# A change to a kernel

A Trainium2 kernel in raw Bass. Each change is traced through the code before it is run; then its result is given, and at the end why.

## The inputs

From the reference program:

~~~python
kernel_name = 'mk_gnn_resnorm_d4_gnn_r8_68a773'
~~~

The reference program's inputs, by name, type and shape:

~~~text
x: float32 [6250, 128]
src: int32 [106250]
dst: int32 [106250]
edge_type_8: int32 [106250]
edge_weight: float32 [106250]
L0_gnn_coef1: float32 [8, 4]
L0_gnn_bases1: float32 [4, 128, 128]
L0_gnn_loopw1: float32 [128, 128]
L0_gnn_bias1: float32 [128]
L0_gnn_coef2: float32 [8, 4]
L0_gnn_bases2: float32 [4, 128, 128]
L0_gnn_loopw2: float32 [128, 128]
L0_gnn_bias2: float32 [128]
L0_gnn_coef3: float32 [8, 4]
L0_gnn_bases3: float32 [4, 128, 128]
L0_gnn_loopw3: float32 [128, 128]
L0_gnn_bias3: float32 [128]
L1_gnn_W: float32 [128, 256]
L1_gnn_b: float32 [128]
L2_gnn_w1: float32 [8, 128, 128]
L2_gnn_sl1: float32 [128, 128]
L2_gnn_b1: float32 [128]
L2_gnn_w2: float32 [8, 128, 128]
L2_gnn_sl2: float32 [128, 128]
L2_gnn_b2: float32 [128]
L3_gnn_W: float32 [128, 256]
L3_gnn_b: float32 [128]
~~~

## The kernel

This version passes the check below. Parts that the changes do not touch are left out, as marked.

~~~python
import concourse.bass as bass
from concourse import mybir
from contextlib import ExitStack
F32 = mybir.dt.float32
BF16 = mybir.dt.bfloat16
I32 = mybir.dt.int32
ALU = mybir.AluOpType
ACT = mybir.ActivationFunctionType
AX = mybir.AxisListType
DVE = mybir.EngineType.DVE
D = 128
N_NODES = 6250
N_EDGES = 106250
N_RELS = 8
N_BASES = 4
WIN = 16
KEYS = WIN * N_RELS
HALF = 8
RING = 2 * HALF
BLOCKS = 8
BLOCK = 104
TILES = BLOCKS * BLOCK
TURNS = TILES // RING
QUAD = 4
QUADS = TURNS // QUAD
CHUNK = 512
SUB = CHUNK // D
CHUNKS = -(-N_NODES // CHUNK)
NP = CHUNKS * CHUNK
LAST = N_NODES - (CHUNKS - 1) * CHUNK
LAG = 4
SHORT_LAG = 2
PARTS = 3
MAX_PASSES = -(-N_NODES // WIN)
FAR = 100000.0
EPS = 1e-5
BLOCKS_OF = NP // D
assert LAST <= D
SPAN = 4
OCTS = D // SPAN
LOWS = -(-N_NODES // OCTS)
COLS = OCTS * LOWS
PER_OCT = 2675
OCT_SHIFT = 19
assert all(n * PER_OCT >> OCT_SHIFT == n // LOWS for n in range(N_NODES))
WINDOWS = NP // SPAN
LANES = WINDOWS // D
STEP = 16
STEPS = TILES * D // STEP
STEP_COLS = STEPS // D
REACH = D // STEP
MAX_SLICES = STEPS // REACH
WHOLE = STEPS - REACH + 1
WEIGHTS_FROM = 4
WEIGHT_BLOCKS = -(-TILES // D)
WEIGHT_ROUNDS = [(0, 4), (4, WEIGHT_BLOCKS)]
assert WHOLE * STEP >= N_EDGES
FILLS = WINDOWS // 2
HALVES = FILLS // 4
LIST_ROUNDS = 12
ROUND_GROUPS = [(t, first, min(first + 4, LANES)) for t in (1, 0, 2) for first in range(0, LANES, 4)]
assert len(ROUND_GROUPS) == LIST_ROUNDS
DST_BLOCKS = -(-N_NODES // D)
PIECE = 448
RANGES = [(0, 4), (4, 8), (8, 12), (12, 14)]
PIECES = RANGES[-1][1]
WIDE = 4 * PIECE
assert PIECES * PIECE == COLS == DST_BLOCKS * D
A_TILES = len(RANGES) * DST_BLOCKS
A_BUFS = 4
N_BUFS = 7
assert A_TILES % A_BUFS == A_TILES % N_BUFS == 0
RANGE_CHUNKS = [[c for c in range(CHUNKS) if a * PIECE < min((c + 1) * CHUNK, COLS) <= b * PIECE] for a, b in RANGES]
STEP_AT = {(r + 1, 4 + 10 * n): c + 1 for r, chunks in enumerate(RANGE_CHUNKS) for n, c in enumerate(chunks)}
NATURAL = KEYS + LOWS
REL, MEAN = "relational", "mean"
LAYERS = [
    dict(kind=REL, src="x", lin=0, add=("x",), norm=False, fills=None),
    dict(kind=REL, src="h", lin=1, add=("h",), norm=False, fills=(0, 0)),
    dict(kind=REL, src="h", lin=2, add=("h", "x"), norm=True, fills=(0, 1)),
    dict(kind=MEAN, mean=0, weighted=True, norm=True),
    dict(kind=REL, src="x", lin=3, add=(), norm=False, fills=(1, 0)),
    dict(kind=REL, src="h", lin=4, add=("x",), norm=True, fills=(1, 1)),
    dict(kind=MEAN, mean=1, weighted=False, norm=True),
]
REL_BEFORE = [sum(x["kind"] == REL for x in LAYERS[:n]) for n in range(len(LAYERS) + 1)]
MEAN_BEFORE = [sum(x["kind"] == MEAN for x in LAYERS[:n]) for n in range(len(LAYERS) + 1)]
NORM_BEFORE = [sum(x["norm"] for x in LAYERS[:n]) for n in range(len(LAYERS) + 1)]
KEPT_BEFORE = [sum(not x["norm"] for x in LAYERS[:n]) for n in range(len(LAYERS) + 1)]
def stored(l):
    return LAYERS[l]["kind"] == MEAN or not LAYERS[l]["norm"]
def chunk_loop(eng, step):
    with eng.Fori(0, CHUNKS // 4) as i:
        for j in range(4):
            step(i * 4 + j, j, i)
    for c in range(CHUNKS // 4 * 4, CHUNKS):
        step(c, c % 4, c // 4)
def edge_passes(eng, P, more, before, turn, opened=None, moved=None):
    with eng.If(more > 0):
        with eng.Fori(0, more) as p:
            if opened:
                opened(p)
            with eng.Fori(0, TURNS) as i:
                turn(i, eng.snap(P * (before * TURNS) + p * TURNS + i))
            if moved:
                moved(p)
def edge_chunks(nc, eng, P, more, before, turn, round_end, step, last, lag):
    def rounds(c):
        start = eng.value_load(round_end[0:1, bass.ds(c, 1)], min_val=0, max_val=TURNS)
        end = eng.value_load(round_end[0:1, bass.ds(c + 1, 1)], min_val=0, max_val=TURNS)
        with eng.If(start < end):
            with eng.Fori(0, end - start) as n:
                i = nc.s_assert_within(start + n, min_val=0, max_val=TURNS - 1,
                                       skip_runtime_bounds_check_because="rounds before end, which is TURNS at most")
                turn(i, eng.snap(P * (before * TURNS) + more * TURNS + i))
        return end
    for c in range(lag):
        step(c, c % 2, c // 2, rounds(c))
    with eng.Fori(lag // 2, CHUNKS // 2) as n:
        for j in range(2):
            step(n * 2 + j, j, n, rounds(n * 2 + j))
    step(CHUNKS - 1, 0, CHUNKS // 2, rounds(CHUNKS - 1))
    for c in range(CHUNKS, last):
        step(c, c % 2, c // 2, None)
def extra_slices(eng, more_slices, run, after=None):
    with eng.If(more_slices > 0):
        with eng.Fori(0, more_slices) as p:
            run(p)
        if after:
            after()
def is_chunk(c):
    return type(c) is not int or 0 <= c < CHUNKS
def range_of(c):
    return [c in chunks for chunks in RANGE_CHUNKS].index(True)
def blocks_of(c):
    return -(-LAST // D) if type(c) is int and c == CHUNKS - 1 else SUB
def held(c):
    return bass.ds(c * CHUNK, blocks_of(c) * D)
def cols(c):
    return bass.ds(c * CHUNK, CHUNK)
def build(nc, x, x_cols, src, src_cols, dst, etype, weight_cols, coefs, bases, loops, rel_ws, mean_ws, biases, mean_biases, out):
    with ExitStack() as ctx:
        def sb(name, shape, dt=F32):
            return ctx.enter_context(nc.sbuf_tensor(name, shape, dt))
        def bank(name):
            return ctx.enter_context(nc.psum_tensor(name, [128, 512], F32))
        def sem(name):
            return ctx.enter_context(nc.semaphore(name))
        tables = [nc.dram_tensor(f"h_table{n}", (NP, D), F32, kind="Internal").ap() for n in range(2)]
        edge_rows = nc.dram_tensor("edge_rows", (STEPS + 1, 3 * D), F32, kind="Internal").ap()
        weight_flat = nc.dram_tensor("weight_flat", (TILES * D,), F32, kind="Internal").ap()
        adjacency, adjacency_more = ([nc.dram_tensor(name + of, (NP * COLS,), dt, kind="Internal").ap()
                                      for of, dt in (("_w", F32), ("_n", BF16))] for name in ("adjacency", "adjacency_more"))
        xT = sb("xT", [D, NP])
        hT = sb("hT", [D, NP])
# ... lines 156 to 172 left out
        def pairs(at, first, n, many):
            return [at[:, first + f * 2 * n:first + (f + 1) * 2 * n].rearrange("p (w n) -> p w n", w=2) for f in range(many)]
        low_hots = pairs(scratch, 0, LOWS, 4) + pairs(spare, 0, LOWS, 4)
        row_hots = pairs(scratch, 8 * LOWS, D, 4) + pairs(spare, 8 * LOWS, D, 1) + pairs(scratch, kept_from, D, 3)
# ... lines 177 to 192 left out
        passes = sb("passes", [1, 2], I32)
        round_end = sb("round_end", [1, CHUNKS + 1], I32)
        tile_i = sb("tile_i", [BLOCK, BLOCKS], I32)
        tile_round = sb("tile_round", [BLOCK, BLOCKS])
# ... lines 197 to 206 left out
        above = sb("above", [D, D])
        counts = sb("counts", [D, LANES])
        through = sb("through", [D, LANES])
        begin = sb("begin", [D, LANES])
# ... lines 211 to 250 left out
        assert sum(blocks for _, blocks in part_homes) >= 2 * DST_BLOCKS
        def x_part(k, n, end):
            at = k * DST_BLOCKS + n
            for home, blocks in part_homes:
                if at < blocks:
                    return home[:, at * D:(at + end - n) * D]
                at -= blocks
        def part_groups():
            cuts, at = {0, 4, DST_BLOCKS}, 0
            for _, blocks in part_homes:
                at += blocks
                cuts |= {at - k * DST_BLOCKS for k in range(2)}
            cuts = sorted(n for n in cuts if 0 <= n <= DST_BLOCKS)
            return list(zip(cuts, cuts[1:]))
        PART_GROUPS = part_groups()
# ... lines 266 to 272 left out
        SUM = [bank("sum0"), bank("sum1")]
        MIXED = bank("mixed")
        MSG = [MIXED[:, h * HALF * WIN:(h + 1) * HALF * WIN] for h in range(2)]
        LIN = [bank("lin0"), bank("lin1")]
        IOTA = bank("iota_ps")
        AGG = bank("agg")
        FILL = [AGG, bank("fill1")]
        SEAM = [MIXED, FILL[1]]
        DENSE = SUM + SEAM
        OWN = IOTA
# ... lines 283 to 330 left out
        X_LOADS = ((0, 3), (3, 6), (6, 9), (9, CHUNKS))
        def dma_before(l, j):
            return sum(stored(n) for n in range(l)) * len(range(j, CHUNKS, 2))
        OPENED = 16
        GATHER_PASS = 16 * TURNS
        def count(P, p, layers_before, i):
            return P * (layers_before * TURNS) + p * TURNS + i
        rows_from = [x] + [tables[(l - 1) % 2] for l in range(1, len(LAYERS))]
        def apart(eng):
            eng.sem_inc(waits_passed, 1)
        def store(eng, l, c, j):
            eng.wait_ge(rows_ready, c + (l * CHUNKS + 5))
            if 1 < l < len(LAYERS) - 1 and type(c) is int and c == CHUNKS - 1:
                eng.dma_start(tables[l % 2][c * CHUNK:c * CHUNK + D, :], rows[:, j, 0, :]).then_inc(rows_dma[j], 16)
            elif l < len(LAYERS) - 1:
                eng.dma_start(tables[l % 2][cols(c), :].rearrange("(k p) d -> p k d", p=D),
                              rows[:, j, :, :]).then_inc(rows_dma[j], 16)
            elif type(c) is int and c == CHUNKS - 1:
                eng.dma_start(out[c * CHUNK:N_NODES, :], rows[0:LAST, j, 0, :]).then_inc(rows_dma[j], 16)
            else:
                eng.dma_start(out[cols(c), :].rearrange("(k p) d -> p k d", p=D),
                              rows[:, j, :, :]).then_inc(rows_dma[j], 16)
        def slices_of(eng):
            eng.wait_ge(slices_set, 1)
            return eng.value_load(slices[0:1, 1:2], min_val=0, max_val=MAX_SLICES - 1)
        @block.sync
        def _(sp):
# ... lines 358 to 364 left out
            P = sp.value_load(passes[0:1, 0:1], min_val=1, max_val=MAX_PASSES)
            def reaching(flat, first, end):
                return bass.AP(tensor=flat.tensor, offset=flat.offset + first * STEP, ap=[[STEP, end - first], [1, D]])
            def table_part(n):
                def part_of(rows_of, parts, k):
                    return rows_of * k // parts, rows_of * (k + 1) // parts
                first, end = part_of(STEPS + 1, QUADS, n)
                sp.dma_start(edge_rows[first:end, 0:D].bitcast(I32), reaching(src, first, end)).then_inc(edges_out, 16)
                first, end = part_of(WHOLE, QUADS, n)
                sp.dma_start(edge_rows[first:end, D:2 * D].bitcast(I32), reaching(dst, first, end)).then_inc(edges_out, 16)
                if n >= WEIGHTS_FROM:
                    sp.wait_ge(weights_out, 32)
                    first, end = part_of(WHOLE, QUADS - WEIGHTS_FROM, n - WEIGHTS_FROM)
                    sp.dma_start(edge_rows[first:end, 2 * D:3 * D], reaching(weight_flat, first, end)).then_inc(edges_out, 16)
            def lay_table():
                more = sp.value_load(passes[0:1, 1:2], min_val=0, max_val=MAX_PASSES - 1)
                for n in range(QUADS):
                    sp.wait_ge(summed[3], sp.snap(more * TURNS + (n * QUAD + QUAD)))
                    apart(sp)
                    table_part(n)
            def load_adjacency(m, matrix, B, pass_of):
# ... lines 386 to 389 left out
                T = sp.snap(pass_of * A_TILES)
# ... lines 391 to 401 left out
            for l, layer in enumerate(LAYERS):
# ... lines 403 to 409 left out
                for h in range(2):
                    sp.wait_ge(messaged[h], sp.snap(P * (REL_BEFORE[l] * TURNS) + 1))
                    apart(sp)
                def restored():
                    if m == 0:
                        sp.wait_ge(list_turned, (more_slices + 2) * LIST_ROUNDS)
                        apart(sp)
# ... lines 417 to 423 left out
        def _(pool):
# ... lines 425 to 437 left out
            nc.gpsimd.iota(chunk_end[:, :], [[CHUNK, CHUNKS]], base=CHUNK, channel_multiplier=0,
                           allow_small_or_imprecise_dtypes=True).then_inc(consts_set, 1)
            nc.gpsimd.memset(round_end[:, 0:1], 0).then_inc(consts_set, 1)
            nc.gpsimd.iota(lane[:, :], [[0, 1]], base=0, channel_multiplier=1,
                           allow_small_or_imprecise_dtypes=True).then_inc(lanes_set, 1)
# ... lines 443 to 448 left out
            P = pool.value_load(passes[0:1, 0:1], min_val=1, max_val=MAX_PASSES)
            more = pool.value_load(passes[0:1, 1:2], min_val=0, max_val=MAX_PASSES - 1)
            def gather_lists():
                for g in range(LANES):
                    nc.gpsimd.indirect_dma_start(
                        out=landed_f[:, g, :, :].rearrange("p t e -> p (t e)"), out_offset=None, in_=edge_rows,
                        in_offset=bass.IndirectOffsetOnAxis(ap=at_i[:, g:g + 1], axis=0)).then_inc(lists_in, 16)
            def gather_again(n, built, passed):
                pool.wait_ge(at_set, pool.snap(n + 1))
# ... lines 458 to 472 left out
            for l, layer in enumerate(LAYERS):
# ... lines 474 to 479 left out
                    def restored():
                        if m == 0:
                            gather_again(more_slices + 1, more_slices + 1, more_slices)
# ... lines 483 to 485 left out
                with pool.Fori(0, P) as p:
# ... lines 487 to 500 left out
                    with pool.If(p < more):
                        pool.wait_ge(summed[3], count(P, p, r, TURNS) + 1)
                        apart(pool)
                        for h in range(2):
# ... lines 505 to 511 left out
        def _(act):
# ... lines 513 to 530 left out
            most, row_of = (BLOCKS - 1) * BLOCK * D, D * (BLOCK - 1)
            act.dma_start(next_i[:, 0:BLOCKS - 1, :], dst[1:1 + most].rearrange("(c p e) -> p c e", p=BLOCK, e=D)).then_inc(steps_in, 16)
            act.dma_start(next_i[0:BLOCK - 1, BLOCKS - 1, :], dst[1 + most:1 + most + row_of].rearrange("(p e) -> p e", e=D))\
               .then_inc(steps_in, 16)
# ... lines 535 to 547 left out
            def keep_x(stage, c, bank):
                act.wait_ge(back_turned, c + (stage * CHUNKS + 5))
                act.activation(xT[:, held(c)], bank[:, 0:blocks_of(c) * D], ACT.Copy).then_inc(x_kept, 1)
            def start_acc(layer, c, j):
                act.wait_ge(acc_lin, c + (REL_BEFORE[LAYERS.index(layer)] * CHUNKS + 1))
                at = cols(c) if layer is LAYERS[0] else held(c)
                act.activation(acc[:, at], LIN[j % 2][:, 0:at.size], ACT.Identity,
                               bias=bias[:, layer["lin"]:layer["lin"] + 1]).then_inc(acc_set, 1)
# ... lines 556 to 569 left out
            def keep_lists(n):
                for turn_of, (t, first, end) in enumerate(ROUND_GROUPS):
                    act.wait_ge(list_turned, n * LIST_ROUNDS + (turn_of + 1))
                    apart(act)
                    act.activation((low_key, row_key, weight_of)[t][:, first * D:end * D],
                                   DENSE[turn_of % 4][:, 0:(end - first) * D], ACT.Copy).then_inc(list_kept, 1)
            def keep_fill(m, matrix, H, at, f):
# ... lines 577 to 583 left out
                if f % 2:
                    act.wait_ge(fill_kept, H * 4 + (f + 3))
                    apart(act)
                    act.dma_start(matrix.rearrange("(w p n) -> p w n", p=D, n=LOWS)[:, bass.ds(at * 8 + 4 * s, 4), :],
                                  staged[m][s].rearrange("p (w n) -> p w n", w=4)).then_inc(a_out[s], 16)
            def build_again(m, B):
                with act.Fori(0, HALVES) as at:
                    H = act.snap(B * HALVES + at)
                    for f in range(4):
                        keep_fill(m, adjacency_more[m], H, at, f)
            act.wait_ge(passes_set, 1)
            act.wait_ge(round_ends_set, 1)
            P = act.value_load(passes[0:1, 0:1], min_val=1, max_val=MAX_PASSES)
            more = act.value_load(passes[0:1, 1:2], min_val=0, max_val=MAX_PASSES - 1)
            more_slices = None
            for l, layer in enumerate(LAYERS):
                rel = layer["kind"] == REL
                r = REL_BEFORE[l]
                if rel:
# ... lines 603 to 605 left out
                    def evacuate_half(h, k, between=None):
                        act.wait_ge(messaged[h], k + 1)
                        for q in (2 * h, 2 * h + 1):
                            act.wait_ge(summed[q], k + 1 + q % 2)
                            act.activation(
                                sums[:, h, :, 4 * (q % 2):4 * (q % 2) + 4, :].rearrange("p r t v -> p t r v"),
                                SUM[q % 2][:, :].rearrange("p (t r v) -> p t r v", t=4, v=WIN),
                                ACT.Copy).then_inc(evacuated[q], 1)
                            if between:
                                between(q % 2)
                    def evacuate(i, k):
                        for h in range(2):
                            evacuate_half(h, k)
                    def evacuate_filling(i, k):
                        m, part_of = layer["fills"]
                        for h in range(2):
                            at = act.snap(i * 2 + (part_of * 2 * TURNS + h))
                            H = act.snap(at + (more_slices + 1) * HALVES) if m else at
                            evacuate_half(h, k, lambda f: keep_fill(m, adjacency[m], H, at, f))
                            for f in (2, 3):
                                keep_fill(m, adjacency[m], H, at, f)
# ... lines 627 to 632 left out
                    def again(p):
                        keep_lists(act.snap(first + p + 1))
                        build_again(m, act.snap(first + p + 1))
                    def restored():
                        if m == 0:
                            keep_lists(act.snap(more_slices + 1))
                    extra_slices(act, more_slices, again, restored)
                def buffer_free(c, j, n):
                    act.wait_ge(rows_dma[j], n * 16 + (16 * dma_before(l, j) + 16))
                if not layer["norm"]:
                    def rows_out(c, j, n, end):
                        if l == 0 and type(c) is int and c == 0:
                            keep_weights()
                        if is_chunk(c - 1):
                            act.wait_ge(y_ready, c + r * CHUNKS)
                            apart(act)
                            act.activation(hT[:, held(c - 1)], y[:, 1 - j, 0:blocks_of(c - 1) * D], ACT.Copy).then_inc(y_kept, 1)
                            act.wait_ge(turned, c + (l * CHUNKS + 2))
                            buffer_free(c - 1, 1 - j, n if j else n - 1)
                            held_by = blocks_of(c - 1)
                            act.activation(rows[:, 1 - j, 0:held_by, :].rearrange("p k d -> p (k d)"), LIN[1 - j][:, 0:held_by * D],
                                           ACT.Copy).then_inc(rows_ready, 1)
                        if is_chunk(c - 2):
                            store(act, l, c - 2, j)
                    edge_passes(act, P, more, r, evacuate)
                    edge_chunks(nc, act, P, more, r, evacuate_filling if layer["fills"] else evacuate, round_end, rows_out,
                                CHUNKS + 2, SHORT_LAG)
                    continue
                n_norm = NORM_BEFORE[l]
                last_layer = l == len(LAYERS) - 1
                def deviate(c, j):
                    act.wait_ge(var_ready, c + (n_norm * CHUNKS + 1))
                    act.activation(std[:, j, :], mv[:, j, :, 1], ACT.Sqrt, bias=eps[:, 0:1]).then_inc(std_ready, 1)
                def normalise(c, j):
                    act.wait_ge(rstd_done, c + (n_norm * CHUNKS + 1))
                    act.wait_ge(rows_dma[j], c // 2 * 16 + (16 * dma_before(l, j) + 16))
                    act.wait_ge(back_turned, n_norm * CHUNKS + 4 if last_layer else c + (n_norm * CHUNKS + 3))
                    for s in range(blocks_of(c)):
                        ins = act.activation(rows[:, j, s, :], y[:, j, s * D:(s + 1) * D], ACT.Identity,
                                             bias=shift[:, j, s:s + 1], scale=rstd[:, j, s:s + 1])
                    ins.then_inc(rows_ready, 1)
                def keep_own(c, j):
                    act.wait_ge(turned, c + (l * CHUNKS + 3))
                    act.wait_ge(rows_ready, c + (l * CHUNKS + 3))
                    act.activation(y[:, j, 0:blocks_of(c) * D], OWN[:, 0:blocks_of(c) * D], ACT.Copy).then_inc(own_kept, 1)
                def norm_step(c, j, n, end):
                    if not rel and is_chunk(c - 1):
                        keep_own(c - 1, 1 - j)
                    if is_chunk(c - 2):
                        deviate(c - 2, j)
                    if is_chunk(c - 3):
                        if not rel:
                            store(act, l, c - 3, 1 - j)
                        else:
                            act.wait_ge(rows_ready, c + (l * CHUNKS + 2))
                            held_by = blocks_of(c - 3)
                            act.activation(hT[:, held(c - 3)], rows[:, 1 - j, 0:held_by, :].rearrange("p k d -> p (k d)"),
                                           ACT.Copy).then_inc(x_rows_kept, 1)
                        if not last_layer:
                            keep_x(n_norm, c - 3, AGG)
                    if not rel and is_chunk(c - 2):
                        normalise(c - 2, j)
                if rel:
                    edge_passes(act, P, more, r, evacuate)
                    edge_chunks(nc, act, P, more, r, evacuate_filling, round_end, norm_step, CHUNKS + 3, LAG)
                else:
                    for c in range(CHUNKS + 3):
                        norm_step(c, c % 2, None, None)
        @block.tensor
        def _(pe):
            for q in (1, 3):
                pe.sem_inc(summed[q], 1)
            for h in range(2):
                pe.sem_inc(messaged[h], 1)
            pe.sem_inc(filled, 8)
            pe.sem_inc(a_multiplied, A_BUFS)
            pe.sem_inc(degrees_turned, 1)
            pe.sem_inc(turned, 2)
            pe.sem_inc(back_turned, 4)
            pe.wait_ge(consts_set, 7)
            pe.wait_ge(low_set, 1)
            for b in range(2):
                for c in range(4):
                    nc.tensor.matmul(SEAM[b][0:1, c * BLOCK:(c + 1) * BLOCK], low[:, 4 * b + c:4 * b + c + 1],
                                     ident[0:BLOCK, 0:BLOCK], start=True, stop=True)
            nc.tensor.matmul(LIN[0][0:1, 0:BLOCK], span[:, :], ident[0:BLOCK, 0:BLOCK],
                             start=True, stop=True).then_inc(turned_in, 1)
            pe.wait_ge(key_set, 1)
            for b in range(2):
                for c in range(4):
                    last = nc.tensor.transpose(SUM[b][:, c * BLOCK:(c + 1) * BLOCK], type_f[:, 4 * b + c, :],
                                               ident[0:BLOCK, 0:BLOCK])
                last.then_inc(turned_in, 1)
            pe.wait_ge(passes_set, 1)
            pe.wait_ge(weights_in, 16 * 4)
            nc.tensor.matmul(AGG[:, 0:3 * N_RELS * N_BASES], ones[0:1, :], coef_row[:, :],
                             start=True, stop=True).then_inc(turned_in, 1)
            def back(layer, c, j, end):
# ... lines 731 to 733 left out
                if layer["kind"] == REL:
                    m, part_of = layer["fills"]
                    kept = (TURNS if end is None else end) * 8 + (part_of * 8 * TURNS + 2)
                    pe.wait_ge(fill_kept, pe.snap(kept + (more_slices + 1) * FILLS) if m else kept)
                    apart(pe)
                for s in range(blocks_of(c)):
                    last = nc.tensor.transpose(AGG[:, s * D:(s + 1) * D], rows[:, j, s, :], ident[:, :])
                last.then_inc(back_turned, 1)
                if layer["kind"] == REL:
                    pe.wait_ge(x_kept, c + (n * CHUNKS + 3))
                    apart(pe)
            def own(layer, c, j):
                r = REL_BEFORE[LAYERS.index(layer)]
                pe.wait_ge(acc_set, c + (r * CHUNKS + 1))
                at = cols(c) if layer is LAYERS[0] else held(c)
                nc.tensor.matmul(LIN[j % 2][:, 0:at.size], loop_w[:, layer["lin"], :],
                                 nodes[layer["src"]][:, at], start=True, stop=True).then_inc(acc_lin, 1)
            def turn_lists(n):
                pe.wait_ge(keys_ready, n + 1)
                apart(pe)
                for turn_of, (t, first, end) in enumerate(ROUND_GROUPS):
                    if turn_of >= 4:
                        pe.wait_ge(list_kept, n * LIST_ROUNDS + (turn_of - 3))
                        apart(pe)
                    for g in range(first, end):
                        last = nc.tensor.transpose(DENSE[turn_of % 4][:, (g - first) * D:(g - first + 1) * D],
                                                   landed_f[:, g, t, :], ident[:, :])
                    last.then_inc(list_turned, 1)
                pe.wait_ge(list_kept, n * LIST_ROUNDS + LIST_ROUNDS)
                apart(pe)
            def fill(number, f, weighted, h=0):
                pe.wait_ge(hots_made, number)
                pe.wait_ge(fill_kept, number)
                for w in range(2):
                    b = h * 4 + f
                    row, of = (row_hots[b], low_hots[b]) if weighted else (row_marks[b], low_marks[b])
                    last = nc.tensor.matmul(FILL[f % 2][:, w * LOWS:(w + 1) * LOWS], row[:, w, :], of[:, w, :], start=True, stop=True)
                last.then_inc(filled, 1)
            def build_again(B, weighted):
                with pe.Fori(0, HALVES) as at:
                    H = pe.snap(B * HALVES + at)
                    for f in range(4):
                        fill(pe.snap(H * 4 + (f + 1)), f, weighted)
            def multiply(pass_of, own_pass, m, between=None):
                T = pe.snap(pass_of * A_TILES)
                banks = pe.snap(pass_of * PIECES)
                for r, (a, b) in enumerate(RANGES):
                    for n in range(DST_BLOCKS):
# ... lines 782 to 791 left out
                        for k, x_k in enumerate(x_of):
                            for s in range(b - a):
# ... lines 794 to 796 left out
                                last = nc.tensor.matmul(DENSE[s][:, 0:PIECE], x_k, (a_in, n_in)[m][t % bufs][:, s * PIECE:(s + 1) * PIECE],
                                                        start=(n == 0 and k == 0), stop=(n == DST_BLOCKS - 1 and k == len(x_of) - 1))
                        last.then_inc(a_multiplied, 1)
                        if between and (r, n) in STEP_AT:
                            between(STEP_AT[r, n])
                turn_degrees(pass_of, m, len(RANGES) - 1, between)
            def turn_degrees(pass_of, m, r, main):
                pe.wait_ge(a_counted, pe.snap(pass_of * A_TILES + (DST_BLOCKS * (r + 1) + 4)))
                apart(pe)
                pe.wait_ge(degrees_kept, pe.snap(pass_of * len(RANGES) + (r + 1)))
                apart(pe)
                if main and r:
                    pe.wait_ge(combined, m * CHUNKS + RANGE_CHUNKS[r - 1][-1] + 1)
                for k in range((RANGES[r][1] - RANGES[r][0]) * PIECE // D):
                    last = nc.tensor.matmul(LIN[0][:, k:k + 1], a_sum[:, k * D:(k + 1) * D], ones[:, 0:1], start=True, stop=True)
                last.then_inc(degrees_turned, 1)
            pe.wait_ge(round_ends_found, 1)
            pe.wait_ge(tables_set, 3)
# ... lines 815 to 820 left out
            P = pe.value_load(passes[0:1, 0:1], min_val=1, max_val=MAX_PASSES)
            more = pe.value_load(passes[0:1, 1:2], min_val=0, max_val=MAX_PASSES - 1)
            more_slices = None
            for l, layer in enumerate(LAYERS):
                rel = layer["kind"] == REL
                r = REL_BEFORE[l]
                if rel:
# ... lines 828 to 842 left out
                    if layer["lin"] < 3:
                        W = mix_w
                        pe.wait_ge(part, layer["lin"] + 1)
                    else:
                        W = rel_w[:, layer["lin"] - 3, :, :]
                        pe.wait_ge(late_weights_in, 48)
                    def opened(p):
                        pe.wait_ge(pass_opened, P * r + p + 1)
                        apart(pe)
                    def messages_filling(i, k):
                        m, part_of = layer["fills"]
                        at = pe.snap(i * 2 + part_of * 2 * TURNS)
                        first = pe.snap(at + (more_slices + 1) * HALVES) if m else at
                        numbers = [pe.snap(first * 4 + (n + 1)) for n in range(8)]
                        def between(h, f):
                            fill(numbers[h * 4 + f], f, m == 0, h)
                        messages(i, k, between)
                    def messages(i, k, between=None):
                        this, following = pe.snap(k + 1), pe.snap(k + 2)
                        landed = pe.snap(i * 16 + (GATHER_PASS * r + 16))
                        taken = [pe.snap(k * 2 + (h + 2)) for h in range(2)]
                        for h in range(2):
                            for q in (2 * h, 2 * h + 1):
                                pe.wait_ge(onehot_ready[q], this)
                                pe.wait_ge(evacuated[(q + 2) % 4], this)
                                for t in range(4):
                                    pe.wait_ge(gathered[4 * q + t], landed)
                                    last = nc.tensor.matmul(SUM[q % 2][:, t * KEYS:(t + 1) * KEYS], rows_in[:, 4 * q + t, :],
                                                            onehot[:, 4 * q + t, :], start=True, stop=True)
                                last.then_inc(summed[q], 1)
                                if between:
                                    between(h, q % 2)
                            pe.wait_ge(evacuated[2 * h + 1], following if h else this)
                            pe.wait_ge(added[HALF - 1], taken[h])
                            for n in range(N_RELS):
                                if between and n == N_RELS // 2:
                                    between(h, 2)
                                last = nc.tensor.matmul(MSG[h][:, 0:HALF * WIN], W[:, n, :],
                                                        sums[:, h, n, :, :].rearrange("p t v -> p (t v)"),
                                                        start=(n == 0), stop=(n == N_RELS - 1))
                            last.then_inc(messaged[h], 1)
                            if between:
                                between(h, 3)
# ... lines 886 to 894 left out
                def mix_sums(c, j):
# ... lines 896 to 900 left out
                    for s in range(blocks_of(c)):
# ... lines 902 to 904 left out
                        nc.tensor.matmul(OWN[:, s * D:(s + 1) * D], xT[:, at:at + D], mean_wT[:, m, 0, :], start=False, stop=True)
                        last = nc.tensor.matmul(LIN[j][:, s * D:(s + 1) * D], acc[:, at:at + D], mean_wT[:, m, 1, :],
                                                start=True, stop=True)
                    last.then_inc(turned, 1)
                def turn(c, j):
                    pe.wait_ge(y_ready, c + (r * CHUNKS + 1))
                    pe.wait_ge(rows_ready, c + (l * CHUNKS + 3))
                    for s in range(blocks_of(c)):
                        last = nc.tensor.transpose(LIN[j][:, s * D:(s + 1) * D], y[:, j, s * D:(s + 1) * D], ident[:, :])
                    last.then_inc(turned, 1)
                def turn_weights():
                    pe.wait_ge(wgt_in, 16)
                    for n, (first, end) in enumerate(WEIGHT_ROUNDS):
                        if n:
                            pe.wait_ge(weights_kept, n)
                        for b in range(first, end):
                            tiles = min(D, TILES - b * D)
                            last = nc.tensor.transpose(AGG[0:tiles, (b - first) * D:(b - first + 1) * D],
                                                       weightT[:, b * D:b * D + tiles], ident[:, :])
                        last.then_inc(weights_turned, 1)
                def mark_steps():
                    pe.wait_ge(steps_marked, 1)
                    pe.wait_ge(weights_kept, 2)
                    for c in range(STEP_COLS):
                        nc.tensor.matmul(AGG[:, 0:LANES], lane_hot[:, c, :], group_hot[:, c, 0:LANES],
                                         start=(c == 0), stop=(c == STEP_COLS - 1))
                    nc.tensor.matmul(AGG[:, 32:33], ones[0:BLOCK, :], unsorted[:, :], start=True, stop=True).then_inc(steps_counted, 1)
                    pe.wait_ge(counts_set, 1)
                    nc.tensor.matmul(AGG[:, 64:64 + LANES], above[:, :], counts[:, :], start=True, stop=True)
                    nc.tensor.matmul(AGG[:, 96:96 + LANES], ones[:, :], counts[:, :], start=True, stop=True).then_inc(counts_summed, 1)
                    pe.wait_ge(need_set, 1)
                    nc.tensor.matmul(AGG[0:1, 128:256], need[:, :], ident[:, :], start=True, stop=True).then_inc(need_turned, 1)
                def rel_step(c, j, n, end):
                    if is_chunk(c - 1):
                        turn(c - 1, 1 - j)
                    if layer["norm"] and is_chunk(c - 3):
                        back(layer, c - 3, 1 - j, end)
                    if l == 0 and type(c) is int and c < 2:
                        (turn_weights, mark_steps)[c]()
                def mean_step(c):
                    if is_chunk(c - 1):
                        mix_sums(c - 1, (c - 1) % 2)
                    if l < len(LAYERS) - 1 and is_chunk(c - 3):
                        back(layer, c - 3, (c - 3) % 2, None)
                if rel:
                    edge_passes(pe, P, more, r, messages, opened)
                    opened(more)
                    edge_chunks(nc, pe, P, more, r, messages_filling if layer["fills"] else messages, round_end, rel_step,
                                CHUNKS + 3 if layer["norm"] else CHUNKS + 1, LAG if layer["norm"] else SHORT_LAG)
                else:
                    def again(p):
                        turn_lists(pe.snap(first + p + 1))
                        build_again(pe.snap(first + p + 1), m == 0)
                        multiply(pe.snap(first + p), p, m)
                    def restored():
                        if m == 0:
                            turn_lists(pe.snap(more_slices + 1))
                    extra_slices(pe, more_slices, again, restored)
                    multiply(pe.snap(first + more_slices), more_slices, m, mean_step)
                    for c in range(RANGE_CHUNKS[-1][0] + 1, CHUNKS + 3):
                        mean_step(c)
        @block.vector
        def _(dve):
            steps_done = [0]
            def link(ins):
                steps_done[0] += 1
                ins.then_inc(dve_step, 1)
                dve.wait_ge(dve_step, steps_done[0])
            for s in range(HALF):
                dve.sem_inc(added[s], 2)
            dve.sem_inc(rows_ready, 4)
            dve.sem_inc(a_counted, A_BUFS)
            dve.sem_inc(range_kept, 1)
# ... lines 978 to 993 left out
            link(nc.vector.tensor_reduce(span_row[:, 0:1], LIN[0][0:1, 0:BLOCK], AX.X, ALU.max))
            for n, more in enumerate((WIN, 0)):
                ins = nc.vector.tensor_scalar(span_i[:, n:n + 1], span_row[:, 0:1], float(more), None, ALU.add)
            link(ins)
            for b in range(2):
# ... lines 999 to 1017 left out
            dve.wait_ge(round_ends_in, 2)
            nc.vector.tensor_copy(round_end[:, 1:CHUNKS + 1], AGG[0:1, 0:CHUNKS]).then_inc(round_ends_set, 1)
            dve.wait_ge(round_ends_set, 1)
            dve.wait_ge(passes_set, 1)
            dve.wait_ge(row_read, 1)
            dve.wait_ge(lanes_set, 2)
            P = dve.value_load(passes[0:1, 0:1], min_val=1, max_val=MAX_PASSES)
            more = dve.value_load(passes[0:1, 1:2], min_val=0, max_val=MAX_PASSES - 1)
            more_slices = None
            for l, layer in enumerate(LAYERS):
# ... lines 1028 to 1063 left out
                def onehots(h, i, k):
                    dve.wait_ge(summed[2 * h + 1], k + 1)
                    each = [D, 4, KEYS]
                    for q in (2 * h, 2 * h + 1):
                        nc.vector.tensor_tensor(onehot[:, 4 * q:4 * q + 4, :], IOTA[:, 0:KEYS].unsqueeze(1).broadcast_to(each),
                                                keyT[:, bass.ds(i * RING + 4 * q, 4)].unsqueeze(2).broadcast_to(each),
                                                ALU.is_equal).then_inc(onehot_ready[q], 1)
# ... lines 1071 to 1164 left out
                def build_again(B, weighted):
                    with dve.Fori(0, HALVES) as at:
                        hots(dve.snap(B * HALVES + at), at, weighted)
                def count_in(pass_of, own_pass, between=None):
                    T = dve.snap(pass_of * A_TILES)
                    bufs = len(a_landed[m])
                    for r, (a, b) in enumerate(RANGES):
# ... lines 1172 to 1205 left out
                        of = slice(a * PIECE // D, b * PIECE // D)
                        nc.vector.tensor_tensor(degrees[:, of], LIN[0][:, 0:wide // D], degrees[:, of], ALU.add).then_inc(degrees_kept, 1)
                        if between:
                            dve.wait_ge(degrees_kept, dve.snap(pass_of * len(RANGES) + (r + 2)))
                            apart(dve)
                            nc.vector.tensor_scalar(share[:, of], degrees[:, of], 1.0, None, ALU.max).then_inc(share_step, 1)
                            dve.wait_ge(share_step, m * len(RANGES) + r + 1)
                            nc.vector.reciprocal(share[:, of], share[:, of]).then_inc(share_set, 1)
                if rel:
                    def fill_at(i, h):
                        of, part_of = layer["fills"]
                        at = dve.snap(i * 2 + (part_of * 2 * TURNS + h))
                        hots(dve.snap(at + (more_slices + 1) * HALVES) if of else at, at, of == 0, h)
                    def opened(p):
                        onehots(0, 0, dve.snap(count(P, p, r, 0)))
                        if layer["fills"] and p is more:
                            fill_at(0, 0)
                        dve.wait_ge(acc_set, 2 + CHUNKS * (r + 1))
                    def turn(i, k, filling=False):
                        onehots(1, i, k)
                        if filling:
                            fill_at(i, 1)
                        adds(0, i, k)
                        with dve.If(i < TURNS - 1):
                            following = nc.s_assert_within(i + 1, min_val=1, max_val=TURNS - 1,
                                                           skip_runtime_bounds_check_because="the condition above")
                            onehots(0, following, k + 1)
                            if filling:
                                fill_at(following, 0)
                        adds(1, i, k)
                    def turn_filling(i, k):
                        turn(i, k, True)
                    def moved(p):
                        nc.vector.tensor_scalar(window[:, :], window[:, :], float(WIN), float(NP - WIN),
                                                ALU.add, ALU.min).then_inc(pass_moved, 1)
                        nc.vector.tensor_scalar(IOTA[:, 0:KEYS], IOTA[:, 0:KEYS], float(KEYS), None, ALU.add)\
                          .then_inc(pass_moved, 1)
                        dve.wait_ge(pass_moved, more * (2 * r) + p * 2 + 2)
                        apart(dve)
                else:
# ... lines 1246 to 1262 left out
                def combine(c, j):
                    dve.wait_ge(turned, c + (l * CHUNKS + 3))
                    dve.wait_ge(own_kept, m * CHUNKS + c + 1)
                    for s in range(blocks_of(c)):
                        b = c * SUB + s
                        ins = nc.vector.scalar_tensor_tensor(y[:, j, s * D:(s + 1) * D], LIN[j][:, s * D:(s + 1) * D],
                                                             share[:, b:b + 1], y[:, j, s * D:(s + 1) * D], ALU.mult, ALU.add)
                    ins.then_inc(combined, 1)
                    dve.wait_ge(combined, m * CHUNKS + c + 1)
                    for s in range(blocks_of(c)):
                        ins = nc.vector.bn_stats(stats[:, j, s, :], y[:, j, s * D:(s + 1) * D])
                    ins.then_inc(stats_done, 1)
                def columns(c, j, end):
                    dve.wait_ge(added[HALF - 1], P * (r * 2 * TURNS) + more * (2 * TURNS) + end * 2 + 2)
                    dve.wait_ge(turned, c + (l * CHUNKS + 1))
                    if not layer["norm"] and not (type(c) is int and c < 2):
                        dve.wait_ge(y_kept, c + (KEPT_BEFORE[l] * CHUNKS - 1))
                    apart(dve)
# ... lines 1281 to 1290 left out
                def moments(c, j):
                    dve.wait_ge(turned, c + (l * CHUNKS + 3))
                    for s in range(blocks_of(c)):
                        ins = nc.vector.bn_stats(stats[:, j, s, :], LIN[j][:, s * D:(s + 1) * D])
                    ins.then_inc(stats_done, 1)
                def variances(c, j):
                    dve.wait_ge(stats_done, c + (n_norm * CHUNKS + 1))
                    apart(dve)
                    for s in range(blocks_of(c)):
                        ins = nc.vector.bn_aggr(mv[:, j, s, :], stats[:, j, s, :])
                    ins.then_inc(var_ready, 1)
                def normalise(c, j):
                    dve.wait_ge(std_ready, c + (n_norm * CHUNKS + 1))
                    if not rel:
                        link(nc.vector.reciprocal(rstd[:, j, :], std[:, j, :]))
                        nc.vector.scalar_tensor_tensor(shift[:, j, :], mv[:, j, :, 0], -1.0, rstd[:, j, :], ALU.mult, ALU.mult)\
                          .then_inc(rstd_done, 1)
                        return
                    nc.vector.reciprocal(rstd[:, j, :], std[:, j, :]).then_inc(rstd_done, 1)
                    dve.wait_ge(rstd_done, c + (n_norm * CHUNKS + 1))
                    dve.wait_ge(back_turned, c + (n_norm * CHUNKS + 3))
                    dve.wait_ge(x_rows_kept, c + (MEAN_BEFORE[l] * CHUNKS + 1))
                    for s in range(blocks_of(c)):
                        new = LIN[j][:, s * D:(s + 1) * D]
                        ins = nc.vector.tensor_scalar(rows[:, j, s, :], new, mv[:, j, s, 0:1],
                                                      rstd[:, j, s:s + 1], ALU.subtract, ALU.mult)
                    ins.then_inc(rows_ready, 1)
                def rel_step(c, j, n, end):
                    if is_chunk(c):
                        columns(c, j, end)
                    if l == 0 and type(c) is int and c < 2:
                        (mark_steps, place_windows)[c]()
                    if not layer["norm"]:
                        return
                    if is_chunk(c - 1):
                        moments(c - 1, 1 - j)
                        variances(c - 1, 1 - j)
                    if is_chunk(c - 2):
                        normalise(c - 2, j)
                def mean_step(c):
                    if is_chunk(c - 1):
                        combine(c - 1, (c - 1) % 2)
                        variances(c - 1, (c - 1) % 2)
                    if is_chunk(c - 2):
                        normalise(c - 2, c % 2)
                if rel:
                    if l == 1:
                        key_lists(0)
                        dve.wait_ge(list_kept, LIST_ROUNDS)
                    edge_passes(dve, P, more, r, turn, opened, moved)
                    opened(more)
                    edge_chunks(nc, dve, P, more, r, turn_filling if layer["fills"] else turn, round_end,
                                rel_step, CHUNKS + 2 if layer["norm"] else CHUNKS + 1, LAG if layer["norm"] else SHORT_LAG)
                else:
                    first = dve.snap((more_slices + 1) * m)
                    def again(p):
                        done = dve.snap(first + p)
                        nc.vector.tensor_scalar(at_f[:, :], at_f[:, :], float(REACH), float(STEPS), ALU.add, ALU.min).then_inc(at_step, 1)
                        dve.wait_ge(at_step, dve.snap(done + 1))
                        apart(dve)
                        nc.vector.tensor_copy(at_i[:, :], at_f[:, :]).then_inc(at_set, 1)
                        key_lists(dve.snap(done + 1))
                        dve.wait_ge(list_kept, dve.snap(done * LIST_ROUNDS + 2 * LIST_ROUNDS))
                        apart(dve)
                        build_again(dve.snap(done + 1), m == 0)
                        count_in(done, p)
                    def restored():
                        if m == 0:
                            nc.vector.tensor_copy(at_f[:, :], begin[:, :]).then_inc(at_step, 1)
                            dve.wait_ge(at_step, more_slices + 1)
                            apart(dve)
                            nc.vector.tensor_copy(at_i[:, :], at_f[:, :]).then_inc(at_set, 1)
                            key_lists(dve.snap(more_slices + 1))
                            dve.wait_ge(list_kept, more_slices * LIST_ROUNDS + 2 * LIST_ROUNDS)
                            apart(dve)
                    extra_slices(dve, more_slices, again, restored)
                    count_in(dve.snap(first + more_slices), more_slices, mean_step)
                    for c in range(RANGE_CHUNKS[-1][0] + 1, CHUNKS + 3):
                        mean_step(c)
def kernel(x, src, dst, edge_type_8, edge_weight,
# ... lines 1371 to 1375 left out
           L3_gnn_W, L3_gnn_b):
    import numpy as _np
    import concourse.bacc as _bacc
    from concourse import mybir as _mybir
    from concourse.bass_utils import run_bass_kernel_spmd as _run
    def padded(edges, value):
        return _np.concatenate([edges, _np.full(TILES * D - N_EDGES, value, edges.dtype)])
    def by_tile(edges):
        return edges.reshape(-1, D).T
    sources = padded(_np.asarray(src), 0)
    sources = _np.concatenate([sources, sources[0:RING * D]])
# ... lines 1387 to 1404 left out
    operands = [nc.dram_tensor(name, array.shape, _mybir.dt.from_np(array.dtype), kind="ExternalInput").ap()
                for name, array in arrays.items()]
    out = nc.dram_tensor("out_0_dram", (N_NODES, D), _mybir.dt.float32, kind="ExternalOutput").ap()
    build(nc, *operands, out)
    r = _run(nc, [arrays], core_ids=[0])
    return r.results[0]["out_0_dram"]
~~~

## The check

Each version is built for the chip and then run in the instruction-level simulator with its race detector on. The run must end, and the outputs must be finite and agree with the reference within bounds. A version can fail by a data race, a semaphore race, a deadlock, NaN or inf, wrong values, a read of memory that it has not written, or a refusal by the build. The simulator fills memory that was never written with NaN and refuses most reads of bytes that still belong to an earlier tile.

## Change 1, to the kernel above

~~~diff
--- before.py
+++ after.py
@@ -8,6 +8,8 @@
 ACT = mybir.ActivationFunctionType
 AX = mybir.AxisListType
 DVE = mybir.EngineType.DVE
+PE = mybir.EngineType.PE
+SCALAR = mybir.EngineType.Activation
 D = 128
 N_NODES = 6250
 N_EDGES = 106250
@@ -28,8 +30,7 @@
 CHUNKS = -(-N_NODES // CHUNK)
 NP = CHUNKS * CHUNK
 LAST = N_NODES - (CHUNKS - 1) * CHUNK
-LAG = 4
-SHORT_LAG = 2
+UNROLLED = 4
 PARTS = 3
 MAX_PASSES = -(-N_NODES // WIN)
 FAR = 100000.0
@@ -104,22 +105,33 @@
                 turn(i, eng.snap(P * (before * TURNS) + p * TURNS + i))
             if moved:
                 moved(p)
-def edge_chunks(nc, eng, P, more, before, turn, round_end, step, last, lag):
-    def rounds(c):
-        start = eng.value_load(round_end[0:1, bass.ds(c, 1)], min_val=0, max_val=TURNS)
-        end = eng.value_load(round_end[0:1, bass.ds(c + 1, 1)], min_val=0, max_val=TURNS)
+def edge_chunks(nc, eng, engine, P, more, before, turn, round_end, step, last):
+    def bounds(c):
+        _, ends = nc.values_load_multi_w_load_instructions(
+            round_end[0:1, bass.ds(c, 2)], engines=[engine], min_val=0, max_val=TURNS)
+        return ends
+    def rounds(c, ends):
+        start, end = ends
         with eng.If(start < end):
             with eng.Fori(0, end - start) as n:
                 i = nc.s_assert_within(start + n, min_val=0, max_val=TURNS - 1,
                                        skip_runtime_bounds_check_because="rounds before end, which is TURNS at most")
                 turn(i, eng.snap(P * (before * TURNS) + more * TURNS + i))
-        return end
-    for c in range(lag):
-        step(c, c % 2, c // 2, rounds(c))
-    with eng.Fori(lag // 2, CHUNKS // 2) as n:
+    ends = bounds(0)
+    rounds(0, ends)
+    for c in range(1, UNROLLED):
+        ends = bounds(c)
+        step(c - 1, (c - 1) % 2, (c - 1) // 2, ends[0])
+        rounds(c, ends)
+    with eng.Fori(UNROLLED // 2, CHUNKS // 2) as n:
         for j in range(2):
-            step(n * 2 + j, j, n, rounds(n * 2 + j))
-    step(CHUNKS - 1, 0, CHUNKS // 2, rounds(CHUNKS - 1))
+            ends = bounds(n * 2 + j)
+            step(n * 2 + (j - 1), 1 - j, n + (j - 1), ends[0])
+            rounds(n * 2 + j, ends)
+    ends = bounds(CHUNKS - 1)
+    step(CHUNKS - 2, 1, CHUNKS // 2 - 1, ends[0])
+    rounds(CHUNKS - 1, ends)
+    step(CHUNKS - 1, 0, CHUNKS // 2, ends[1])
     for c in range(CHUNKS, last):
         step(c, c % 2, c // 2, None)
 def extra_slices(eng, more_slices, run, after=None):
@@ -655,8 +667,8 @@
                         if is_chunk(c - 2):
                             store(act, l, c - 2, j)
                     edge_passes(act, P, more, r, evacuate)
-                    edge_chunks(nc, act, P, more, r, evacuate_filling if layer["fills"] else evacuate, round_end, rows_out,
-                                CHUNKS + 2, SHORT_LAG)
+                    edge_chunks(nc, act, SCALAR, P, more, r, evacuate_filling if layer["fills"] else evacuate, round_end, rows_out,
+                                CHUNKS + 2)
                     continue
                 n_norm = NORM_BEFORE[l]
                 last_layer = l == len(LAYERS) - 1
@@ -694,7 +706,7 @@
                         normalise(c - 2, j)
                 if rel:
                     edge_passes(act, P, more, r, evacuate)
-                    edge_chunks(nc, act, P, more, r, evacuate_filling, round_end, norm_step, CHUNKS + 3, LAG)
+                    edge_chunks(nc, act, SCALAR, P, more, r, evacuate_filling, round_end, norm_step, CHUNKS + 3)
                 else:
                     for c in range(CHUNKS + 3):
                         norm_step(c, c % 2, None, None)
@@ -949,8 +961,8 @@
                 if rel:
                     edge_passes(pe, P, more, r, messages, opened)
                     opened(more)
-                    edge_chunks(nc, pe, P, more, r, messages_filling if layer["fills"] else messages, round_end, rel_step,
-                                CHUNKS + 3 if layer["norm"] else CHUNKS + 1, LAG if layer["norm"] else SHORT_LAG)
+                    edge_chunks(nc, pe, PE, P, more, r, messages_filling if layer["fills"] else messages, round_end, rel_step,
+                                CHUNKS + 3 if layer["norm"] else CHUNKS + 1)
                 else:
                     def again(p):
                         turn_lists(pe.snap(first + p + 1))
@@ -1339,8 +1351,8 @@
                         dve.wait_ge(list_kept, LIST_ROUNDS)
                     edge_passes(dve, P, more, r, turn, opened, moved)
                     opened(more)
-                    edge_chunks(nc, dve, P, more, r, turn_filling if layer["fills"] else turn, round_end,
-                                rel_step, CHUNKS + 2 if layer["norm"] else CHUNKS + 1, LAG if layer["norm"] else SHORT_LAG)
+                    edge_chunks(nc, dve, DVE, P, more, r, turn_filling if layer["fills"] else turn, round_end,
+                                rel_step, CHUNKS + 2 if layer["norm"] else CHUNKS + 1)
                 else:
                     first = dve.snap((more_slices + 1) * m)
                     def again(p):
~~~

### Trace

1. The diff, in order.
   - Constants: `PE` and `SCALAR` are added beside `DVE`. `LAG = 4` and `SHORT_LAG = 2` give way to `UNROLLED = 4`.
   - `edge_chunks`: new `bounds(c)` reads two int32 of `round_end` with one call. `rounds(c, ends)` no longer loads. The prologue, the `Fori` and the tail are rewritten, and the `lag` parameter goes.
   - Four callers (ACT non-norm, ACT norm, PE, DVE) pass an engine name and drop the lag.
   - No buffer, bank, semaphore or wait is added or removed.

2. Sizes. `CHUNKS` = ceil(6250/512) = 13, `TURNS` = 832/16 = 52, and `round_end` is [1, 14] int32.

3. Does the order of rounds and steps change on an engine? Before: rounds(0), step(0), rounds(1), step(1), and so on to rounds(12), step(12), then `range(CHUNKS, last)`.
   After, prologue: `rounds(0, ends)`. Then c=1 gives bounds(1), step(0), rounds(1); c=2 gives bounds(2), step(1), rounds(2); c=3 gives bounds(3), step(2), rounds(3).
   Loop n=2..5 (`CHUNKS // 2` = 6). At n=2, j=0: bounds(4), step(2·2−1 = 3), rounds(4); j=1: bounds(5), step(4), rounds(5). At n=3: step(5), rounds(6), step(6), rounds(7). At n=5: step(9), rounds(10), step(10), rounds(11).
   Tail: bounds(12), step(11), rounds(12), step(12).
   Every rounds(c) still precedes step(c), which still precedes rounds(c+1). Only the loading of bounds(c) has moved ahead of step(c−1). All three engines share this function, so the cross-engine order of waits and increments is unaltered.

4. Are `j` and `n` right for each step? The contract is j = c%2 and n = c//2.
   - Prologue: `(c - 1) % 2, (c - 1) // 2` are exact.
   - Loop, j=0: `step(n * 2 + (j - 1), 1 - j, n + (j - 1), ...)` is step(2n−1, 1, n−1). For n=2 that is (3, 1, 1), and 3//2 = 1.
   - Loop, j=1: (2n, 0, n). For n=5 that is (10, 0, 5).
   - Tail: (11, 1, 5) and (12, 0, 6).
   One user is ACT's `buffer_free(c - 1, 1 - j, n if j else n - 1)`. At c=3 it waits on `rows_dma[0]` with n=1, as chunk 2 needs; at c=4, on `rows_dma[1]` with n−1 = 1, as chunk 3 needs. These agree with the previous values.

5. Does `end` keep its meaning? Previously step(c) received `round_end[c + 1]`. Now step(c−1) receives `ends[0]` of bounds(c), which is `round_end[c]`, the same word. At the last chunk, step(12) receives `ends[1]` = `round_end[13]`.
   Had step(11) been given `ends[1]` of bounds(12), DVE's `columns` would have waited for `added[HALF - 1]` from rounds not yet issued, and would have hung. The code passes `ends[0]` there. The wait in `columns`, `... + end * 2 + 2`, therefore refers only to rounds already issued on DVE. PE's `kept = end * 8 + ...` in `back` has the same value as before.

6. Could a value be read after its register has been reloaded? `ends` is reassigned by each `bounds`, and each step takes the pair just loaded, before the matching `rounds` uses it. Nothing loaded in one `Fori` trip is used in a later trip. The tail loads its own pair, and `rounds(0, ends)` uses the first pair at once. No value crosses a loop edge.

7. Python-int versus runtime chunk numbers. Norm layers ran ints 0..3 and runtime 4..11; non-norm ran ints 0 and 1 and runtime 2..11. Now both run ints 0..2, runtime 3..10, then ints 11 and 12.
   `is_chunk` returns true for any runtime c, so the smallest look-back matters. Runtime c=3 in a norm layer calls for chunk c−3 = 0, which exists. Non-norm layers look back at most 2, to chunk 1.
   Special cases on int c: `l == 0 and type(c) is int and c < 2` still receives ints 0 and 1, for `turn_weights`, `mark_steps` and `place_windows`. `keep_weights` hangs on int c=0. `c == CHUNKS - 1` is reached only with int 12, including c−1, c−2 and c−3 in the epilogue.
   In non-norm layers `columns` skips `y_kept` only for int c<2. At int c=2 in layer 0 it waits for 2 + 0·13 − 1 = 1, that is chunk 0 kept. ACT increments that in its step 1, which needs `y_ready` for chunk 0 only. No circle arises.

8. New int cases beside the last block. Step 11 as an int has `blocks_of(11)` = 4, because only 12 is reduced; `cols` and `held` give 11·512 onward. In non-norm layers `store(act, l, c - 2, j)` at int 11 stores chunk 9 by the general branch, as a runtime 9 would. In norm layers step 11 uses chunks 10, 9 and 8 with four blocks each. These agree.

9. Bounds and initialisation of the new read. `round_end[0:1, bass.ds(c, 2)]` covers c and c+1. In the loop c ≤ 11 reaches word 12; the tail reaches words 12 and 13, inside 14. Word 0 is memset by Pool under `consts_set`; DVE writes words 1..13 and increments `round_ends_set`. ACT waits `round_ends_set, 1` before its layers, and DVE waits for it itself. PE waits `round_ends_found` in the printed lines, and lines 815 to 820 are left out, but its old `value_load` read the same words from layer 0's first round. The earliest new read, bounds(0), sits where the old rounds(0) load sat; bounds(1) now comes before step(0) instead of after it, and no printed line writes `round_end` after that preamble.

10. Is the load itself accepted? It is issued for one named engine, the one whose callback encloses it: PE under tensor, DVE under vector, Activation under scalar. The loop index in the slice belongs to that same engine. Each value carries 0..52, as before. The call's returned pair is unpacked as `_, ends`, then `start, end = ends`, and two elements fit. The Trainium skill does not say how this load is lowered; no printed line contradicts its legality. Two values live across a step rather than one is a small register cost, with no visible limit reached.

11. `adds`, `keep_weights`, part of `keep_fill`, part of `columns` and part of `back` are left out. They receive the same chunk, parity and end values, though some chunk numbers swap int for runtime form.

12. Weighing. The change moves loads ahead of the step and alters no order of compute, wait or increment. The riskiest new access is the two-word load at runtime c; it is closed by c ≤ 11 in the loop, the tail's c = 12 against 14 words, and the preamble waits. The riskiest handover is `end` to step(11), closed by `ends[0]`. The residual doubt is the builder's handling of the new load and engine names. The forecast is a pass.

Verdict before the run: it passes the check (chance of passing: 86 in 100).

### Result

The version passed the check.

## Why change 1 passed

A near version was refused by the build:

~~~text
loaded_wait: it waits on a semaphore against a value that is loaded from memory and that nothing bounds; a chip waits for ever on a negative one: load it with value_load(min_val=, max_val=), which asserts them, or wait against max(value, 0): ['Activation_tmp_20414', 'Activation_tmp_20419', 'Activation_tmp_20462', 'Activation_tmp_20467', 'Activation_tmp_20506', 'Activation_tmp_20511', 'Activation_tmp_20552', 'Activation_tmp_20557', 'Activa
~~~

From that version to this one:

~~~diff
--- before.py
+++ after.py
@@ -109,6 +109,5 @@
     def bounds(c):
         _, ends = nc.values_load_multi_w_load_instructions(
-            round_end[0:1, bass.ds(c, 2)], engines=[engine], min_val=0, max_val=TURNS,
-            skip_runtime_bounds_check_because="ends of rounds are counts of turns, TURNS at most")
+            round_end[0:1, bass.ds(c, 2)], engines=[engine], min_val=0, max_val=TURNS)
         return ends
     def rounds(c, ends):
~~~

The easiest place to break was the load in `bounds(c)`, because its values end up in semaphore waits. `ends` feeds `end` into waits such as `dve.wait_ge(added[HALF - 1], ... + end * 2 + 2)` in `columns`. `start` feeds `i = nc.s_assert_within(start + n, ...)`, and through `turn` it feeds waits such as `act.wait_ge(messaged[h], k + 1)`.

The near version differed only in passing `skip_runtime_bounds_check_because=...` to this load. The build refused it: a wait "against a value that is loaded from memory and that nothing bounds", because a chip waits for ever on a negative one. The rule comes from the message. The message asks for bounds that are asserted, or a wait against `max(value, 0)`, and stating `min_val=0, max_val=TURNS` beside a skip did not count. In this version the same call without the skip keeps them asserted. The message names Activation temporaries; that they come from the waits on `i` in the ACT rounds is likely, not printed.

In the passing kernel before the change, the two `eng.value_load(..., min_val=0, max_val=TURNS)` calls protected these waits.

The reordering itself is sound: rounds(c) still precedes step(c), and step(c-1) takes `ends[0]`, which is `round_end[c]`, the word the old code returned as `end`.

The trace in hindsight. The forecast was right. Steps 3 to 5 carried it: order, parity and `end` recount correctly, down to step(11) taking `ends[0]` and step(12) taking `ends[1]`. No conclusion is false here; step 6's wording is too wide, since step(12) takes its pair after `rounds(CHUNKS - 1, ends)` has used it, which does no harm because nothing reloads that pair.

Step 10 came near the real risk with "Each value carries 0..52, as before", but it did not ask whether that range is asserted at run time or whether the values reach waits. It left the load's acceptance by the builder open, and the result settles that.

Step 5's hang for a wrong `end` is not run; it needs chunk 12 to have rounds and rests on `adds`, which is left out. Step 9 leans on the unprinted PE preamble, and step 11 names some other omissions.

To carry over. When a change swaps the call that loads a loop bound or count, follow the value into every semaphore wait and check that its range is still asserted at the load: here a stated `min_val` and `max_val` with the runtime check skipped was refused.
